# A change to a kernel

A Trainium2 kernel in Tile. Each change is traced through the code before it is run; then its result is given, and at the end why.

## The inputs

The reference program's inputs, by name, type and shape:

~~~text
x: float32 [1250, 512]
src: int32 [40000]
dst: int32 [40000]
L0_gnn_W_self: float32 [512, 512]
L0_gnn_W_neigh: float32 [512, 512]
L0_gnn_b: float32 [512]
L0_ffn_Wr_sp: float32 [512, 8]
L0_ffn_br_sp: float32 [8]
L0_ffn_Wr_fq: float32 [512, 8]
L0_ffn_br_fq: float32 [8]
L0_ffn_Ws1: float32 [512, 256]
L0_ffn_bs1: float32 [256]
L0_ffn_Ws2: float32 [256, 512]
L0_ffn_bs2: float32 [512]
L0_ffn_W1_sp: float32 [8, 512, 256]
L0_ffn_b1_sp: float32 [8, 256]
L0_ffn_W2_sp: float32 [8, 256, 512]
L0_ffn_b2_sp: float32 [8, 512]
L0_ffn_W1_fq: float32 [8, 512, 256]
L0_ffn_b1_fq: float32 [8, 256]
L0_ffn_W2_fq: float32 [8, 256, 512]
L0_ffn_b2_fq: float32 [8, 512]
L1_gnn_Wk: float32 [512, 256]
L1_gnn_bk: float32 [256]
L1_gnn_Wq: float32 [512, 256]
L1_gnn_bq: float32 [256]
L1_gnn_Wv: float32 [512, 256]
L1_gnn_bv: float32 [256]
L1_gnn_Wa: float32 [256, 512]
L1_gnn_ba: float32 [512]
L1_gnn_Wf: float32 [512, 512]
L1_gnn_bf: float32 [512]
L1_ffn_W_gate: float32 [512, 8]
L1_ffn_b_gate: float32 [8]
L1_ffn_W_thr: float32 [512, 1]
L1_ffn_b_thr: float32 [1]
L1_ffn_W_exp: float32 [8, 512, 512]
L1_ffn_b_exp: float32 [8, 512]
~~~

## The kernel

This version passes the check below. Parts that the changes do not touch are left out, as marked.

~~~python
from contextlib import ExitStack
import concourse.bass as bass
import concourse.tile as tile
from concourse import mybir
from concourse.bass import ds
from concourse.masks import make_identity
from concourse._compat import with_exitstack
FP = mybir.dt.float32
FR = mybir.dt.float32r
HP = mybir.dt.float16
I32 = mybir.dt.int32
U16 = mybir.dt.uint16
AF = mybir.ActivationFunctionType
OP = mybir.AluOpType
AX = mybir.AxisListType
PE = mybir.EngineType.PE
ACT = mybir.EngineType.Activation
DVE = mybir.EngineType.DVE
N = 1250
D = 512
E = 8
H = 8
DK = 32
NE = 40000
TP = 125
NT = N // TP
KD = D // 128
# ... lines 28 to 33 stand in the diff
NP = 1256
GE = 500
NG = NE // GE
GC = GE // TP
EC = NE // TP
CW = 14
W = 44
NC = N + W
BEHIND = 1
NSTEP = 2 * KD + NT * (2 * KD + 1)
MAGIC = 1.5 * 2.0 ** 23
@with_exitstack
def kernel_body(ctx: ExitStack, tc: tile.TileContext, a: dict, out: bass.AP):
    nc = tc.nc
    PS = bass.MemoryType.PSUM
    const = ctx.enter_context(tc.tile_pool(name="const", bufs=1))
    persist = ctx.enter_context(tc.tile_pool(name="persist", bufs=1))
    dram = ctx.enter_context(tc.tile_pool(name="dram", bufs=1, space=bass.MemoryType.DRAM))
    stage = ctx.enter_context(tc.tile_pool(name="stage", bufs=2))
    small = ctx.enter_context(tc.tile_pool(name="small", bufs=3))
    xnp = ctx.enter_context(tc.tile_pool(name="xnp", bufs=2))
    def tok(i):
        return slice(i * TP, (i + 1) * TP)
    def wide(i):
        return slice(i * TP, i * TP + 128)
    def split(hi, lo, src, engine=nc.vector):
        nc.scalar.copy(hi, src)
        engine.tensor_tensor(lo, src, hi.bitcast(FP), OP.subtract)
    def fill(s, *parts):
        at, shapes = 0, []
        for m in parts:
            k, c = m.shape[0] // 128, m.shape[1]
            nc.sync.dma_start(s[:, at:at + k * c].rearrange("p (k c) -> p k c", k=k),
                              m.rearrange("(k p) c -> p k c", p=128))
            shapes.append((at, k, c))
            at += k * c
        return s, shapes
    def fetch(stage, *parts):
        return fill(stage.tile([128, KD * D], FP, name="ws", tag="ws"), *parts)
    def halves(fetched, pool, which=None, first=0, by_pool=False):
        s, shapes = fetched
        r = []
        for q, (at, k, c) in enumerate(shapes):
            if which in (None, q):
                hi, lo = (pool.tile([128, k, c], FR, name=f"{n}{first + q}", tag=f"{n}{first + q}") for n in ("wh", "wl"))
                split(hi, lo, s[:, at:at + k * c].rearrange("p (k c) -> p k c", k=k), nc.gpsimd if by_pool else nc.vector)
                r.append((hi, lo))
        return r
    def mm3(ps, lhs, rhs, start=True, stop=True):
        n = len(lhs)
        for q, ((lh, ll), (rh, rl)) in enumerate(zip(lhs, rhs)):
            nc.tensor.matmul(ps, lh, rh, start=start and q == 0, stop=False)
            nc.tensor.matmul(ps, lh, rl, start=False, stop=False)
            nc.tensor.matmul(ps, ll, rh, start=False, stop=stop and q == n - 1)
    ident = const.tile([128, 128], FP, name="ident")
    make_identity(nc, ident)
    eps = const.tile([TP, 1], FP, name="eps")
    nc.gpsimd.memset(eps, EPS)
    identr = const.tile([128, 128], FR, name="identr")
# ... lines 93 to 99 stand in the diff
    def clear(q):
        b = OV + 4 * q
        nc.sync.dma_start(Ysd[b * 128:(b + 4) * 128, :].rearrange("(p b) (h c) -> p (b h) c", p=128, h=2),
                          zeros[:, None, :].to_broadcast([128, 8, D // 2]))
    nc.sync.dma_start(xnd[N:, :].rearrange("p (h c) -> p h c", h=2), zeros[:NU * 256 - N, None, :].to_broadcast([NU * 256 - N, 2, D // 2]))
    wr = const.tile([128, KD, 2, E], FP, name="wr")
    br = const.tile([TP, 2, E], FP, name="br")
    for s, n in enumerate(("sp", "fq")):
        nc.sync.dma_start(wr[:, :, s, :], a[f"L0_ffn_Wr_{n}"].rearrange("(k p) e -> p k e", p=128))
        nc.sync.dma_start(br[:, s, :], a[f"L0_ffn_br_{n}"][None, :].to_broadcast([TP, E]))
    lgt = const.tile([TP, S, E], FP, name="lgt")
    slot_i = const.tile([TP, S], I32, name="slot_i")
    gate = const.tile([TP, S], FP, name="gate")
    dif = const.tile([TP, S, E], FP, name="dif")
    O = const.tile([TP, NT + 1, 2 * E], HP, name="O")
    nc.gpsimd.memset(O[:, NT, :], 0.0)
    e_i = const.tile([TP, E], I32, name="e_i")
    nc.gpsimd.iota(e_i, pattern=[[1, E]], base=0, channel_multiplier=0)
# ... lines 118 to 124 left out
    def scales(mv, i=None):
        both = small.tile([TP, 2], FP, name="both") if i is None else kept[:, i, :]
        rstd, shift = both[:, 0:1], both[:, 1:2]
        nc.vector.reciprocal(rstd, mv[:, 1:2])
        nc.vector.scalar_tensor_tensor(shift, mv[:, 0:1], -1.0, rstd, op0=OP.mult, op1=OP.mult)
# ... lines 130 to 132 left out
    def normed(i, scales, by_vector=False, pool=None):
        xn = (pool or xnp).tile([TP, D], FP, name="xn")
        if by_vector:
            nc.vector.tensor_scalar(xn, x[:, i, :], scales[0], scales[1], op0=OP.mult, op1=OP.add)
            return xn
        nc.scalar.activation(xn, x[:, i, :], AF.Identity, bias=scales[1], scale=scales[0])
        return xn
    def transposed(hi, lo, src, psum):
        pt = psum.tile([128, KD, TP], FP, name="pt", tag="sm")
        for k in range(KD):
            nc.tensor.transpose(pt[:, k, :], src[:, k * 128:(k + 1) * 128], ident[:TP, :TP])
        split(hi, lo, pt)
# ... lines 145 to 154 left out
    def features(r, psum):
        pt = psum.tile([128, KD, TP + 1], FR, name="ptr", tag="sm")
# ... lines 157 to 159 left out
    def spread(i, rows, xt, psum):
        xn = normed(i, stats(i))
# ... lines 162 to 166 left out
            r = psum.tile([128, KD, TP], FP, name="pt", tag="sm")
# ... lines 168 to 190 left out
    def sm(psum, name):
        return psum.tile([128, BANK], FP, name=name, tag="sm")
    regs = const.tile([1, NG * GC + 1], I32, name="regs")
    gctx = ExitStack()
# ... lines 195 to 197 left out
    pre = pre_ctx.enter_context(tc.tile_pool(name="pre", bufs=1))
# ... lines 199 to 202 left out
    nc.gpsimd.iota(ci, pattern=[[1, NT * CW]], base=0, channel_multiplier=0)
# ... lines 204 to 211 left out
    fetched = [fetch(stage, a[n]) for n in ("W_neighT", "W_selfT")]
# ... lines 213 to 216 left out
    with gctx as ph:
        pss = ph.enter_context(tc.tile_pool(name="pss", bufs=4, space=PS))
# ... lines 219 to 251 left out
        hi = pre.tile([NG, GE], FP, name="hi")
        nc.vector.tensor_scalar(hi, ids_i[:, 0, :], 1.0 / TP, -0.496, op0=OP.mult, op1=OP.add)
        nc.vector.tensor_scalar(hi, hi, MAGIC, MAGIC, op0=OP.add, op1=OP.subtract)
        lo = pre.tile([NG, GE], FP, name="lo")
        nc.vector.scalar_tensor_tensor(lo, hi, -float(TP), ids_i[:, 0, :], op0=OP.mult, op1=OP.add)
        nc.vector.scalar_tensor_tensor(dl, hi, float(CW), dl, op0=OP.mult, op1=OP.add)
# ... lines 258 to 264 left out
        wp = ph.enter_context(tc.tile_pool(name="wp", bufs=2))
# ... lines 266 to 268 left out
        def prepared(i):
            xn = normed(i, stats(i))
# ... lines 271 to 276 left out
        def steps():
            ws = []
            for f in fetched:
                hi, lo = (wp.tile([128, KD, D], FR, name=n, tag=n) for n in ("wh", "wl"))
                for k in range(KD):
                    part = f[0][:, k * D:(k + 1) * D]
# ... lines 283 to 316 left out
        bad_v = nc.values_load(regs[0:1, NG * GC:], min_val=0, max_val=1,
                               skip_runtime_bounds_check_because="an indicator")
        with tc.If(bad_v == 0) as cond:
            with ExitStack() as arm:
                with tc.tile_pool(name="oh", bufs=4) as oh, \
                        tc.tile_pool(name="psc", bufs=4, space=PS) as psc:
# ... lines 323 to 367 left out
                with tc.tile_pool(name="ctp", bufs=2) as ctp, tc.tile_pool(name="psct", bufs=4, space=PS) as psct:
# ... lines 369 to 396 left out
        with cond.Else():
            with ExitStack() as arm:
                cp = arm.enter_context(tc.tile_pool(name="scp", bufs=1))
                psc = arm.enter_context(tc.tile_pool(name="spsc", bufs=1, space=PS))
# ... lines 401 to 413 left out
                oh = arm.enter_context(tc.tile_pool(name="soh", bufs=2))
# ... lines 415 to 451 left out
    def stacked_rows(pool, rows, name):
        n = sum(r.shape[0] for r in rows)
        s = xnp.tile([n, D], FP, name="stk", tag="xn")
        at = 0
        for r in rows:
            nc.sync.dma_start(s[at:at + r.shape[0]], r)
            at += r.shape[0]
        t = pool.tile([96, D], FR, name=name)
        nc.vector.memset(t.bitcast(FP), 0.0)
        for q in (0, 64):
            nc.scalar.copy(t[q:q + n], s)
        nc.vector.tensor_tensor(t[32:32 + n], s, t[:n].bitcast(FP), OP.subtract)
        return t
    def stacked_gates(pool, G, n, psum, name):
        t = pool.tile([96, NP], FR, name=name)
        nc.gpsimd.memset(t.bitcast(FP), 0.0)
        for i0 in range(0, NT, 4):
            ni = min(4, NT - i0)
            pt = psum.tile([128, BANK], FP, name="ptg", tag="sm")
            for i in range(ni):
                nc.tensor.transpose(pt[:n, tok(i)], G[:, i0 + i, :], ident[:TP, :TP])
            src, c = pt[:n, :ni * TP], slice(i0 * TP, (i0 + ni) * TP)
            for q in range(2):
                nc.scalar.copy(t[32 * q:32 * q + n, c], src)
            nc.vector.tensor_tensor(t[64:64 + n, c], src, t[:n, c].bitcast(FP), OP.subtract)
        return t
    MID = 3
    bctx, psctx, wqctx = ExitStack(), ExitStack(), ExitStack()
    bp = bctx.enter_context(tc.tile_pool(name="bp", bufs=1))
    pss = psctx.enter_context(tc.tile_pool(name="bps", bufs=8, space=PS))
    with ExitStack() as ph:
        stage2 = ph.enter_context(tc.tile_pool(name="bstage", bufs=2))
        stages = [stage2, stage2, stage, stage]
        ep = ph.enter_context(tc.tile_pool(name="ep", bufs=2))
        b1 = bp.tile([128, 2 * E + 1, 2], FP, name="b1")
        nc.sync.dma_start(b1, a["b1_rows"].rearrange("e p m -> p e m"))
        list_i = bp.tile([128, NB], I32, name="list_i")
        regs2 = bp.tile([1, 9], I32, name="regs2")
        hsh, hsl = (bp.tile([128, 2, NU * 256], FR, name=n) for n in ("hsh", "hsl"))
        def rows_of(cols):
            xg = ep.tile([128, 2, D], FR, name="xg", tag="xg", bufs=4)
            for q in range(2):
                nc.gpsimd.indirect_dma_start(xg[:, q, :].bitcast(FP), None, xnd[:, :],
                                             bass.IndirectOffsetOnAxis(ap=cols[:, q:q + 1], axis=0))
            return xg
        def turned(xg):
            xs = [ep.tile([128, KD, 256], FR, name=f"xs{q}", tag=f"xs{q}") for q in range(2)]
            for b in range(2):
                pt = pss.tile([128, KD, 128], FR, name="ptx", tag="sm")
                for k in range(KD):
                    nc.tensor.transpose(pt[:, k, :], xg[:, b, k * 128:(k + 1) * 128], identr)
                split(*(t[:, :, b * 128:(b + 1) * 128] for t in xs), pt.bitcast(FP))
            return xs
        def first_product(xs, w1, bias, h=None, lo=nc.vector):
# ... lines 506 to 527 left out
            xg = ep.tile([128, 2, D], FR, name="xg", tag="xg", bufs=4)
# ... lines 529 to 545 left out
        fp = fr.enter_context(tc.tile_pool(name="fp", bufs=1))
        with tc.high_priority():
# ... lines 548 to 554 left out
            cols = room[:, 128:256]
            nc.vector.tensor_copy(cols, cols_i)
            ones, below = (room[:, 256 + 64 * q:256 + 64 * (q + 1)].bitcast(HP)[:, :TP] for q in range(2))
            nc.gpsimd.memset(ones, 1.0)
            nc.gpsimd.affine_select(below, ones, pattern=[[1, TP]], compare_op=OP.is_gt, fill=0.0,
                                    base=0, channel_multiplier=-1)
            tri = room[:, 384:640].rearrange("p (e f) -> p e f", e=2 * E)
            nc.gpsimd.memset(tri, 1.0)
            nc.gpsimd.affine_select(tri, tri, pattern=[[1, 2 * E], [-1, 2 * E]], compare_op=OP.is_ge, fill=0.0,
                                    base=0, channel_multiplier=0)
            node_i = room[:, 640:640 + S].bitcast(I32)
            nc.gpsimd.iota(node_i, pattern=[[TP, NT], [0, 2]], base=0, channel_multiplier=1)
            node = room[:, 680:680 + S // 2].bitcast(HP)
# ... lines 568 to 580 left out
        with tc.high_priority():
            O8 = O[:, :NT].rearrange("p i (s e) -> p (i s) e", s=2)
            pr = pss.tile([TP, NT + 1, 2 * E], FP, name="prk", tag="sm")
# ... lines 584 to 587 left out
            rank = fp.tile([TP, S], FP, name="rank")
# ... lines 589 to 591 left out
            blk = fp.tile([TP, S], FP, name="blk")
            nc.vector.tensor_scalar(blk, rank, 1.0 / 128, -0.498, op0=OP.mult, op1=OP.add)
            nc.vector.tensor_scalar(blk, blk, MAGIC, MAGIC, op0=OP.add, op1=OP.subtract)
            row = fp.tile([TP, S], HP, name="row")
            nc.vector.scalar_tensor_tensor(row, blk, -128.0, rank, op0=OP.mult, op1=OP.add)
            more = fp.tile([TP, 2 * E], FP, name="more")
# ... lines 598 to 600 left out
            tm = fp.tile([TP, 2 * E, 2 * E], FP, name="tm")
            nc.vector.tensor_tensor(tm, tri, more[:, None, :].to_broadcast([TP, 2 * E, 2 * E]), OP.mult)
            ends = fp.tile([TP, 2 * E], FP, name="ends")
# ... lines 604 to 610 left out
            first = fp.tile([TP, 2, S], FP, name="first")
# ... lines 612 to 619 left out
            blkh = fp.tile([TP, S], HP, name="blkh")
            nc.vector.tensor_tensor(blkh, blk, far, OP.add)
            R = fp.tile([TP, 128, S], HP, name="R")
            nc.vector.tensor_tensor(R, colsS, row[:, None, :].to_broadcast([TP, 128, S]), OP.is_equal)
            B = fp.tile([TP, NB, S], HP, name="B")
# ... lines 625 to 632 left out
        with tc.high_priority(2000):
            pli = pss.tile([128, NB], FP, name="pli", tag="sm")
# ... lines 635 to 637 left out
            own = fp.tile([1, 8, 2 * E], FP, name="own")
            nc.vector.tensor_tensor(own, ends[0:1, None, :].to_broadcast([1, 8, 2 * E]),
                                    cols[0:1, :8, None].to_broadcast([1, 8, 2 * E]), OP.is_le)
            num = fp.tile([1, 9], FP, name="num")
# ... lines 642 to 649 left out
        def biases():
# ... lines 651 to 654 left out
            G = fp.tile([TP, NT, 2 * E + 1], FP, name="G")
# ... lines 656 to 666 left out
        why = dict(min_val=0, skip_runtime_bounds_check_because="clamped above")
# ... lines 668 to 670 left out
        def weights(z):
            st = stages[z % 4]
            if order[z] is None:
                return of_any(nc.values_load(regs2[0:1, 1:2], engines=SPe, max_val=2 * E - 1, **why), st)
            return early[z] if z in early else fetch(st, a["W1_all"][order[z]], a["W2_all"][order[z]]), b1[:, order[z] + 1, :]
        def bring(z):
            return weights(z) + (rows_of(list_i[:, block(z):block(z) + 2]),)
        def gather(i):
            yg = ep.tile([TP, D], FP, name="yg", tag="yg", bufs=2)
# ... lines 680 to 683 left out
        got = [bring(z) for z in range(3)]
        def first(z):
            xs = turned(got[z][2])
            w1, = halves(got[z][0], ep, 0, by_pool=z == 0)
            return lambda: first_product(xs, w1, got[z][1])
        nxt = first(0)
        n_ov = nc.values_load(regs2[0:1, 0:1], max_val=8, **why)
        with tc.For_i(1, n_ov, 1) as k:
            ex = nc.values_load(regs2[0:1, ds(k + 1, 1)], engines=SPe, max_val=2 * E - 1, **why)
            f, bias = of_any(ex, stage)
            cur = ep.tile([128, 2], I32, name="cur", tag="cur")
# ... lines 695 to 699 left out
        nxt = first(1)
        n = len(order)
        done = 0
        for z in range(n):
# ... lines 704 to 708 left out
            if z + 2 < n:
                nxt = first(z + 2)
            second_product(h, w2, Ysd[block(z) * 128:(block(z) + 2) * 128, :])
            h = h1
            if z == 2:
                Gs, b2s = biases()
                fr.close()
                wq = wqctx.enter_context(tc.tile_pool(name="wq", bufs=1, side="right"))
            if z == n - 4:
                f_qk = fetch(stage2, a["L1_gnn_Wq"], a["L1_gnn_Wk"])
            if z == n - 3:
                f_v = fetch(stage, a["L1_gnn_Wv"])
            if z == n - 1:
                wqk = halves(f_qk, wq, by_pool=True)
                wv, = halves(f_v, wq, first=2, by_pool=True)
# ... lines 724 to 730 left out
    THIRDS = [(0, 500, 4), (500, 500, 4), (1000, 250, 2)]
    COLS = [500, 500, 256]
    Qd = dram.tile([2, H * DK, NP], FP, name="Qd")
    Kd = dram.tile([2, H * DK, NP], FP, name="Kd")
    dend = dram.tile([2, 2, 2, 2000], FP, name="dend")
    actx = ExitStack()
    QSs, CTs, num, den, oT, o1 = {}, {}, {}, {}, {}, {}
    def queries(t, pr):
        c0, n, _ = THIRDS[t]
        q = ap.tile([96, 2, BANK], FR, name="QS", tag="QS")
        if COLS[t] > n:
            nc.gpsimd.memset(q[:, :, n:COLS[t]].bitcast(FP), 0.0)
        for z, h in enumerate((0, 0, 1)):
            nc.sync.dma_start(q[z * DK:(z + 1) * DK, :, :n].bitcast(FP),
                              Qd[h, pr * 64:(pr + 1) * 64, c0:c0 + n].rearrange("(h p) c -> p h c", p=DK))
        return q
    with ExitStack() as fr:
        f2 = fr.enter_context(tc.tile_pool(name="df2", bufs=3, side="right"))
        fp = fr.enter_context(tc.tile_pool(name="dfp", bufs=1, side="right"))
# ... lines 750 to 752 left out
        bv = fp.tile([TP, H * DK], FP, name="bv")
        nc.sync.dma_start(bv, a["L1_gnn_bv"][None, :].to_broadcast([TP, H * DK]))
        xTh, xTl = (fp.tile([128, KD, NP], FR, name=n) for n in ("dxTh", "dxTl"))
        for t in (xTh, xTl):
            nc.gpsimd.memset(t[:, :, N:].bitcast(FP), 0.0)
        ready, parts, last = {}, {}, []
        def in_order(r):
            last[:] = [r.ins]
# ... lines 761 to 767 stand in the diff
                parts[i], r = sums(i)
            in_order(r)
        def normal(i):
            with tc.issue_after(last[0]):
                rstd, shift = scales(parts[i])
                one = f2.tile([TP, 1], FP, name="one")
                r = nc.vector.tensor_scalar(one, rstd, 1.0, None, op0=OP.add)
            in_order(r)
            ready[i] = normed(i, (rstd, shift), pool=f2)
            nc.scalar.activation(x[:, i, :], x[:, i, :], AF.Identity, bias=shift, scale=one)
        def queries_keys(t, q, m):
            c0, n, _ = THIRDS[t]
            w = COLS[t]
            c = slice(c0, c0 + n)
            dst = (Qd, Kd)[q]
            f = slice(m * 128, (m + 1) * 128)
            p = sm(pss, "pqk")
            mm3(p[:, :w], [(wqk[q][0][:, k, f], wqk[q][1][:, k, f]) for k in range(KD)],
                [(xTh[:, k, c0:c0 + w], xTl[:, k, c0:c0 + w]) for k in range(KD)])
            hi, lo = (f2.tile([128, 500], FR, name=nm)[:, :n] for nm in ("qh", "ql"))
            b = bqk[:, q, m:m + 1]
            nc.scalar.activation(hi, p[:, :n], AF.Identity, bias=b)
            nc.vector.scalar_tensor_tensor(lo, p[:, :n], b, hi.bitcast(FP), op0=OP.add, op1=OP.subtract)
            for z, s in enumerate((hi, lo)):
                nc.sync.dma_start(dst[z, f, c], s.bitcast(FP))
# ... lines 793 to 796 left out
        def values(i):
            p = sm(pss, "pv")
            mm3(p[:, :H * DK], [(xTh[:, k, wide(i)], xTl[:, k, wide(i)]) for k in range(KD)],
                [(wv[0][:, k, :], wv[1][:, k, :]) for k in range(KD)])
            pairs = dict(q=2, d=DK)
            nc.vector.tensor_tensor(V[:, i, :, 0::2, :], p[:TP, :H * DK].rearrange("p (h q d) -> p h q d", **pairs),
                                    bv.rearrange("p (h q d) -> p h q d", **pairs), OP.add)
        def turn(i):
            transposed(xTh[:, :, tok(i)], xTl[:, :, tok(i)], ready[i], pss)
        def front(names):
            for n in names.split():
# ... lines 808 to 814 left out
                elif k == "t":
                    turn(i)
# ... lines 817 to 822 left out
        bctx.close()
        ap = actx.enter_context(tc.tile_pool(name="ap", bufs=2))
        KS = ap.tile([96, H, NP], FR, name="KS", bufs=1)
        nc.gpsimd.memset(KS[:, :, N:].bitcast(FP), 0.0)
        V = ap.tile([TP, NT, H // 2, 3, DK], FP, name="V", bufs=1)
        nc.gpsimd.memset(V[:, :, :, 1, :], 1.0)
        front("v0 v1 k00 v2 t4 a7 b6 k01 v3 t5 a8 b7 q00 v4 t6 a9 b8 q01 v5 t7")
        QSs[0, 0] = queries(0, 0)
        front("b9 k10 v6 t8 k11 v7 t9 k20 k21 v8 v9")
# ... lines 832 to 838 stand in the diff
    pso = lctx.enter_context(tc.tile_pool(name="dpso", bufs=2, space=PS))
    def counts(t, j):
        c0, n, _ = THIRDS[t]
        ct = ap.tile([TP, 500], U16, name="ct", tag="ct", bufs=11)
        nc.sync.dma_start(ct[:, :n], CTd[j, :, c0:c0 + n])
        return ct
    steps = [(t, pr, j) for t in range(3) for pr in range(H // 2) for j in range(NT)]
    for j in range(NT):
        CTs[0, j] = counts(0, j)
    whole = {n: [e1.tile([128, k, D], FR, name=f"{n}{q}") for q in range(2)] for n, k in (("wa", 2), ("wf", KD))}
    wa, wf = whole["wa"], whole["wf"]
    def part(w, f, k):
        src = f[0][:, k * D:(k + 1) * D]
        nc.vector.tensor_copy(w[0][:, k, :], src)
        nc.gpsimd.tensor_tensor(w[1][:, k, :], src, w[0][:, k, :].bitcast(FP), OP.subtract)
# ... lines 854 to 856 left out
    bf = e1.tile([TP, D], FP, name="bf")
    nc.sync.dma_start(bf, a["L1_gnn_bf"][None, :].to_broadcast([TP, D]))
    def score(s):
        t, pr, j = steps[s]
        c0, n, _ = THIRDS[t]
        if j == 2:
            nxt = (t, pr + 1) if pr < 3 else (t + 1, 0)
            if nxt[0] < 3:
                QSs[nxt] = queries(*nxt)
        if pr == 3 and t < 2 and j >= 2:
            CTs[t + 1, j - 2] = counts(t + 1, j - 2)
        if pr == 0 and t > 0 and j < 2:
            CTs[t, 8 + j] = counts(t, 8 + j)
        p = psc.tile([128, 2, BANK], FP, name="sc")
        w = COLS[t]
        for q in range(2):
            nc.tensor.matmul(p[:, q, :w], KS[:, 2 * pr + q, wide(j)], QSs[t, pr][:, q, :w], start=True, stop=True)
        ex = ex_pool.tile([TP, 2, BANK], FP, name="ex", tag="ex")
        nc.scalar.activation(ex[:, :, :n], p[:TP, :, :n], AF.Exp, scale=float(DK) ** -0.5)
        nc.vector.scalar_tensor_tensor(ex[:, :, :n], ex[:, :, :n], 3.0e38,
                                       CTs[t, j][:, None, :n].to_broadcast([TP, 2, n]), op0=OP.min, op1=OP.mult)
        return ex
    def weighed(t, pr, po):
        n = THIRDS[t][1]
        m = pr // 2
        if pr % 2 == 0:
            num[m] = e1.tile([128, 500], FP, name=f"num{m}", tag="num", bufs=2)
            den[m] = e1.tile([128, 500], FP, name=f"den{m}", tag="den", bufs=2)
        for q in range(2):
            r = slice((pr % 2 * 2 + q) * DK, (pr % 2 * 2 + q + 1) * DK)
            v, w = (po[(3 * q + z) * DK:(3 * q + z + 1) * DK, :n] for z in (0, 1 - 2 * q))
            nc.scalar.activation(num[m][r, :n], v, AF.Relu)
            if t < 2:
                nc.scalar.copy(den[m][r, :n], w)
                nc.sync.dma_start(dend[0, t, m, None, (2 * (pr % 2) + q) * 500:(2 * (pr % 2) + q + 1) * 500], den[m][r, :n][:1])
            else:
                nc.vector.tensor_scalar(den[m][r, :n], w, 1.2e-38, None, op0=OP.max)
    def shares(t, m):
# ... lines 895 to 900 stand in the diff
            nc.vector.tensor_scalar(sq, sq, 1.2e-38, None, op0=OP.max)
            nc.vector.reciprocal(sq, sq)
            nc.sync.dma_start(dend[1, t, m].rearrange("(a b) -> a b", b=16), sq)
            for h in range(4):
                nc.sync.dma_start(den[m][h * DK:(h + 1) * DK], dend[1, t, m, None, h * 500:(h + 1) * 500].to_broadcast([DK, 500]))
            nc.gpsimd.tensor_tensor(num[m], num[m], den[m], OP.mult)
        else:
            nc.vector.reciprocal(den[m][:, :n], den[m][:, :n])
            nc.vector.tensor_tensor(num[m][:, :n], num[m][:, :n], den[m][:, :n], OP.mult)
        nc.scalar.copy(oT[t][0][:, m, :n], num[m][:, :n])
        (nc.gpsimd if t < 2 else nc.vector).tensor_tensor(
            oT[t][1][:, m, :n], num[m][:, :n], oT[t][0][:, m, :n].bitcast(FP), OP.subtract)
    def out_a(t, f, bank):
        n, w = THIRDS[t][1], COLS[t]
        if f == 0:
            o1[t] = [e1.tile([128, KD, 504], FR, name=f"o1{q}", tag=f"o1{q}") for q in range(2)]
            for o in o1[t]:
# ... lines 918 to 926 stand in the diff
        nc.gpsimd.tensor_tensor(lo, g[:, :n], hi.bitcast(FP), OP.subtract)
    def out_f(t, u, bank):
        i = THIRDS[t][0] // TP + u
# ... lines 930 to 941 stand in the diff
    later = []
    for s, (t, pr, j) in enumerate(steps):
        if s == 8:
            f_a = fetch(stage, a["L1_gnn_Wa"])
            f_f = fetch(stage, a["L1_gnn_Wf"])
# ... lines 947 to 952 stand in the diff
        if j == 0:
            po = bank("po")
        for q in range(2):
            nc.tensor.matmul(po[q * 64:(q + 1) * 64, :n], V[:, j, pr, q:q + 2, :], exs[s][:, q, :n],
                             start=(j == 0), stop=(j == NT - 1))
        del exs[s]
        if j == NT - 1:
            weighed(t, pr, po)
            if pr % 2:
                shares(t, pr // 2)
# ... lines 963 to 1061 stand in the diff
    import concourse.bacc as _bacc
    import concourse.tile as _tile
    from concourse import mybir as _mybir
    from concourse.bass_utils import run_bass_kernel_spmd as _run
    v = {n: _np.asarray(x) for n, x in inputs.items()}
    def cols(b):
        return b.reshape(b.shape[0], -1, 128).transpose(2, 0, 1)
    v["W_selfT"] = v.pop("L0_gnn_W_self").T
    v["W_neighT"] = v.pop("L0_gnn_W_neigh").T
    v["b1_rows"] = cols(_np.concatenate(
        [v.pop("L0_ffn_bs1")[None], v.pop("L0_ffn_b1_sp"), v.pop("L0_ffn_b1_fq")])).transpose(1, 0, 2)
    for q in (1, 2):
        v[f"W{q}_all"] = _np.concatenate([v.pop(f"L0_ffn_W{q}_{s}") for s in ("sp", "fq")])
    for n in ("bq", "bk", "ba"):
        v[f"{n}_cols"] = cols(v.pop(f"L1_gnn_{n}")[None])[:, 0]
    nc = _bacc.Bacc("TRN2", target_bir_lowering=False, num_devices=1)
    arrays, args = {}, {}
    for name, x in v.items():
        x = _np.ascontiguousarray(x)
        arrays[f"in_{name}_dram"] = x
        args[name] = nc.dram_tensor(f"in_{name}_dram", x.shape, _mybir.dt.from_np(x.dtype),
# ... lines 1083 to 1088 left out
~~~

## The check

Each version is built for the chip and then run in the instruction-level simulator with its race detector on. The run must end, and the outputs must be finite and agree with the reference within bounds. A version can fail by a data race, a semaphore race, a deadlock, NaN or inf, wrong values, a read of memory that it has not written, or a refusal by the build. The simulator fills memory that was never written with NaN and refuses most reads of bytes that still belong to an earlier tile. Tile gives a tile its slot at its first write; tiles of one tag take their slots in the order in which the code first writes them, while other ready work may be reordered; a deadlock over slots is found when the kernel is built.

## Change 1, to the kernel above

~~~diff
--- before.py
+++ after.py
@@ -28,6 +28,8 @@
 S = 2 * NT
 OV = 2 * E
 NB = OV + 16 + 2 * E
+SE = E - 2
+XB, XS = NT, 5
 EPS = 1e-5
 BANK = 512
 NU = 5
@@ -93,7 +95,7 @@
     nc.vector.tensor_copy(identr, ident)
     x = persist.tile([TP, NT, D], FP, name="x")
     kept = const.tile([TP, NT, 2], FP, name="kept")
-    Ysd = dram.tile([NB * 128, D], FP, name="Ysd")
+    Ysd = dram.tile([SE * XB * 128, D], FP, name="Ysd")
     xnd = dram.tile([NU * 256, D], FP, name="xnd")
     zeros = const.tile([128, D // 2], FP, name="zeros")
     nc.vector.memset(zeros, 0.0)
@@ -761,7 +763,7 @@
         def summed(i):
             yg = f2.tile([TP, D], FP, name="yg")
             c = 2 * i + 1
-            nc.gpsimd.indirect_dma_start(yg, None, Ysd[:, :],
+            nc.gpsimd.indirect_dma_start(yg, None, Ysd[:NB * 128, :],
                                          bass.IndirectOffsetOnAxis(ap=slot_i[:, c:c + 1], axis=0))
             with tc.issue_after(last[0]) if last else ExitStack():
                 nc.vector.scalar_tensor_tensor(x[:, i, :], yg, gate[:, c:c + 1], x[:, i, :], op0=OP.mult, op1=OP.add)
@@ -832,7 +834,8 @@
         front("q10 q11 q20 q21")
     psctx.close()
     wqctx.close()
-    octx, lctx = ExitStack(), ExitStack()
+    octx, lctx, gctx = ExitStack(), ExitStack(), ExitStack()
+    gc = gctx.enter_context(tc.tile_pool(name="gc", bufs=1, side="right"))
     e1 = octx.enter_context(tc.tile_pool(name="de1", bufs=1, side="right"))
     e2 = octx.enter_context(tc.tile_pool(name="de2", bufs=2, side="right"))
     psc = lctx.enter_context(tc.tile_pool(name="dpsc", bufs=3, space=PS))
@@ -895,6 +898,9 @@
         n = THIRDS[t][1]
         if m == 0:
             oT[t] = [e1.tile([128, 2, 500], FR, name=f"oT{q}", tag=f"oT{q}") for q in range(2)]
+            if COLS[t] > n:
+                for o in oT[t]:
+                    nc.gpsimd.memset(o[:, :, n:COLS[t]].bitcast(FP), 0.0)
         if t < 2:
             sq = e2.tile([TP, 16], FP, name="sq", tag="sq")
             nc.sync.dma_start(sq, dend[0, t, m].rearrange("(a b) -> a b", b=16))
@@ -918,9 +924,9 @@
                 nc.gpsimd.memset(o[:, :, n:n + 4].bitcast(FP), 0.0)
         p = bank("pa")
         fs = slice(f * 128, (f + 1) * 128)
-        mm3(p[:, :n], [(wa[0][:, m, fs], wa[1][:, m, fs]) for m in range(2)],
-            [(oT[t][0][:, m, :n], oT[t][1][:, m, :n]) for m in range(2)])
-        g = e2.tile([128, 500], FP, name="g1", tag="g1")
+        mm3(p[:, :w], [(wa[0][:, m, fs], wa[1][:, m, fs]) for m in range(2)],
+            [(oT[t][0][:, m, :w], oT[t][1][:, m, :w]) for m in range(2)])
+        g = e2.tile([128, D], FP, name="g1", tag="gr", bufs=3)
         nc.scalar.activation(g[:, :n], p[:, :n], AF.Relu, bias=ba[:, f:f + 1])
         hi, lo = (o[:, f, :n] for o in o1[t])
         nc.vector.tensor_copy(hi, g[:, :n])
@@ -930,12 +936,47 @@
         p = bank("pf")
         mm3(p, [tuple(o[:, k, u * TP:u * TP + 128] for o in o1[t]) for k in range(KD)],
             [(wf[0][:, k, :], wf[1][:, k, :]) for k in range(KD)])
-        r = e2.tile([TP, D], FP, name="r", tag="r")
+        r = e2.tile([TP, D], FP, name="r", tag="gr", bufs=3)
         nc.vector.tensor_tensor(r, p[:TP], bf, OP.add)
         nc.vector.scalar_tensor_tensor(x[:, i, :], r, 0.0, x[:, i, :], op0=OP.max, op1=OP.add)
         stats(i, True)
     def bank(name):
         return pso.tile([128, BANK], FP, name=name, tag="po")
+    E1 = E + 2
+    def prepared_gates():
+        g = {}
+        s = gc.tile([128, KD, E1], FP, name="wg_s")
+        nc.gpsimd.memset(s[:, :, E:], 0.0)
+        nc.sync.dma_start(s[:, :, :E], a["L1_ffn_W_gate"].rearrange("(k p) e -> p k e", p=128))
+        nc.sync.dma_start(s[:, :, E:E + 1], a["L1_ffn_W_thr"].rearrange("(k p) e -> p k e", p=128))
+        g["w"] = [gc.tile([128, KD, E1], FR, name=f"wg{q}") for q in range(2)]
+        nc.vector.tensor_copy(g["w"][0], s)
+        nc.gpsimd.tensor_tensor(g["w"][1], s, g["w"][0].bitcast(FP), OP.subtract)
+        g["b"] = gc.tile([TP, E1], FP, name="bg")
+        nc.gpsimd.memset(g["b"], 0.0)
+        nc.sync.dma_start(g["b"][:, :E], a["L1_ffn_b_gate"][None, :].to_broadcast([TP, E]))
+        nc.sync.dma_start(g["b"][:, E:E + 1], a["L1_ffn_b_thr"][None, :].to_broadcast([TP, 1]))
+        ints = gc.tile([TP, 128], I32, name="gints")
+        nc.gpsimd.iota(ints, pattern=[[1, 128]], base=0, channel_multiplier=0)
+        g["cols"] = gc.tile([TP, 128], FP, name="gcols")
+        nc.vector.tensor_copy(g["cols"], ints)
+        g["colsh"] = gc.tile([TP, 128], HP, name="gcolsh")
+        nc.vector.tensor_copy(g["colsh"], ints)
+        g["cols1"] = gc.tile([TP, 128], HP, name="gcols1")
+        nc.vector.tensor_scalar(g["cols1"], g["cols"], 1.0, None, op0=OP.add)
+        nint = gc.tile([TP, NT], I32, name="nint")
+        nc.gpsimd.iota(nint, pattern=[[TP, NT]], base=0, channel_multiplier=1)
+        g["node"] = gc.tile([TP, NT], HP, name="gnode")
+        nc.vector.tensor_copy(g["node"], nint)
+        g["ones"], g["below"] = (gc.tile([TP, TP], HP, name=f"g{n}") for n in ("ones", "below"))
+        nc.gpsimd.memset(g["ones"], 1.0)
+        nc.gpsimd.affine_select(g["below"], g["ones"], pattern=[[1, TP]], compare_op=OP.is_gt, fill=0.0,
+                                base=0, channel_multiplier=-1)
+        g["tri"] = gc.tile([1, SE, SE], FP, name="gtri")
+        nc.gpsimd.memset(g["tri"], 1.0)
+        nc.gpsimd.affine_select(g["tri"], g["tri"], pattern=[[1, SE], [-1, SE]], compare_op=OP.is_ge, fill=0.0,
+                                base=0, channel_multiplier=0)
+        return g
     AHEAD = 3
     ex_pool = lctx.enter_context(tc.tile_pool(name="dex", bufs=5))
     exs = {s: score(s) for s in range(AHEAD)}
@@ -947,6 +988,11 @@
             todo = [(wa, f_a, k) for k in range(2)] + [(wf, f_f, k) for k in range(KD)]
         if s % 4 == 3 and s > 12 and todo:
             part(*todo.pop(0))
+        if s in (40, 45, 50):
+            clear((NB - OV) // 4 + (s - 40) // 5)
+        if s == 50:
+            gs = prepared_gates()
+            w_next = [fetch(stage, a["L1_ffn_W_exp"][e]) for e in range(2)]
         if s + AHEAD < len(steps):
             exs[s + AHEAD] = score(s + AHEAD)
         n = THIRDS[t][1]
@@ -963,99 +1009,233 @@
             if later:
                 for fn, u in later.pop(0):
                     fn(tt, u, bank)
-            if pr == 3:
+            if pr == 3 and t < 2:
                 later = [[]] * t + [[(out_a, f) for f in range(KD)], [(out_f, u) for u in range(2)],
                                     [(out_f, u) for u in range(2, THIRDS[t][2])]]
                 tt = t
-    for part in later:
-        for fn, u in part:
-            fn(tt, u, bank)
     lctx.close()
     actx.close()
-    octx.close()
+    xn2d = dram.tile([N, D], FP, name="xn2d")
     with ExitStack() as ph:
         lp = ph.enter_context(tc.tile_pool(name="lp", bufs=1))
         wp = ph.enter_context(tc.tile_pool(name="lwp", bufs=2))
+        fx = ph.enter_context(tc.tile_pool(name="fx", bufs=3))
         pss = ph.enter_context(tc.tile_pool(name="lps", bufs=8, space=PS))
-        fetched = [fetch(stage, a["L1_ffn_W_exp"][e]) for e in range(2)]
-        E1 = E + 1
-        wg_s = lp.tile([128, KD, E1], FP, name="wg_s")
-        nc.sync.dma_start(wg_s[:, :, :E], a["L1_ffn_W_gate"].rearrange("(k p) e -> p k e", p=128))
-        nc.sync.dma_start(wg_s[:, :, E:], a["L1_ffn_W_thr"].rearrange("(k p) e -> p k e", p=128))
-        wg = [lp.tile([128, (KD - 1) * E1 + 128], FR, name=f"wg{q}") for q in range(2)]
-        for t in wg:
-            nc.gpsimd.memset(t[:, KD * E1:].bitcast(FP), 0.0)
-        split(wg[0][:, :KD * E1], wg[1][:, :KD * E1], wg_s.rearrange("p k e -> p (k e)"))
-        bg = lp.tile([TP, E1], FP, name="bg")
-        nc.sync.dma_start(bg[:, :E], a["L1_ffn_b_gate"][None, :].to_broadcast([TP, E]))
-        nc.sync.dma_start(bg[:, E:], a["L1_ffn_b_thr"][None, :].to_broadcast([TP, 1]))
-        bexp = stacked_rows(lp, [a["L1_ffn_b_exp"]], "bexp")
         xTh, xTl = (lp.tile([128, KD, NP], FR, name=n) for n in ("gxTh", "gxTl"))
         for t in (xTh, xTl):
             nc.gpsimd.memset(t[:, :, N:].bitcast(FP), 0.0)
-        lgT = lp.tile([E1, NP], FP, name="glgT")
-        def gates(c0):
-            p = sm(pss, "pg")
-            mm3(p[:, :418], [tuple(t[:, k * E1:k * E1 + 128] for t in wg) for k in range(KD)],
-                [(xTh[:, k, c0:c0 + 418], xTl[:, k, c0:c0 + 418]) for k in range(KD)])
-            nc.scalar.copy(lgT[:, c0:c0 + 418], p[:E1, :418])
-        fx = ph.enter_context(tc.tile_pool(name="fx", bufs=3))
-        for i in range(NT):
+        W1 = lp.tile([TP, NT, E1], FP, name="W1")
+        G = lp.tile([TP, NT, E], FP, name="gG")
+        O = lp.tile([TP, NT + 1, SE], HP, name="gO")
+        nc.gpsimd.memset(O[:, NT, :], 0.0)
+        def weights(f):
+            hi, lo = (wp.tile([128, KD, D], FR, name=n, tag=n) for n in ("wh", "wl"))
+            for k in range(KD):
+                src = f[0][:, k * D:(k + 1) * D]
+                nc.vector.tensor_copy(hi[:, k, :], src)
+                nc.gpsimd.tensor_tensor(lo[:, k, :], src, hi[:, k, :].bitcast(FP), OP.subtract)
+            return hi, lo
+        def turn(i):
             xn = normed(i, (kept[:, i, 0:1], kept[:, i, 1:2]), i % 2, fx)
+            nc.sync.dma_start(xn2d[tok(i), :], xn)
             transposed(xTh[:, :, tok(i)], xTl[:, :, tok(i)], xn, pss)
-            if i == 1:
-                w = halves(fetched[0], wp)[0]
-            if i in (3, 6, 9):
-                gates((i // 3 - 1) * 418)
-        pl = pss.tile([TP, NT, E1], FP, name="gpl", tag="sm")
-        for i in range(NT):
-            nc.tensor.transpose(pl[:, i, :], lgT[:, tok(i)], ident[:E1, :E1])
-        W1 = lp.tile([TP, NT, E1], FP, name="W1")
-        nc.vector.tensor_tensor(W1, pl, bg[:, None].to_broadcast([TP, NT, E1]), OP.add)
-        mx = lp.tile([TP, NT], FP, name="gmx")
-        wide8 = [TP, NT, E]
-        nc.vector.tensor_reduce(mx, W1[:, :, :E], AX.X, OP.max)
-        nc.vector.tensor_tensor(W1[:, :, :E], W1[:, :, :E], mx[:, :, None].to_broadcast(wide8), OP.subtract)
-        nc.vector.tensor_scalar(W1[:, :, E:], W1[:, :, E:], -1.0, None, op0=OP.mult)
-        nc.scalar.activation(W1, W1, AF.Exp)
-        den = lp.tile([TP, NT], FP, name="gden")
-        nc.vector.tensor_reduce(den, W1[:, :, :E], AX.X, OP.add)
-        nc.vector.reciprocal(den, den)
-        thr = lp.tile([TP, NT], FP, name="thr")
-        nc.vector.tensor_scalar(thr[:, :, None], W1[:, :, E:], 1.0, None, op0=OP.add)
-        nc.vector.reciprocal(thr, thr)
-        nc.vector.tensor_scalar(thr, thr, 0.25, None, op0=OP.mult)
-        G = lp.tile([TP, NT, E], FP, name="gG")
-        nc.vector.tensor_tensor(G, W1[:, :, :E], den[:, :, None].to_broadcast(wide8), OP.mult)
-        nc.vector.tensor_tensor(G, G, thr[:, :, None].to_broadcast(wide8), OP.subtract)
-        nc.vector.tensor_scalar(G, G, 0.0, None, op0=OP.max)
-        nc.vector.tensor_reduce(den, G, AX.X, OP.add)
-        nc.vector.scalar_tensor_tensor(den, den, 0.0, den, op0=OP.is_equal, op1=OP.add)
-        nc.vector.reciprocal(den, den)
-        nc.vector.tensor_tensor(G, G, den[:, :, None].to_broadcast(wide8), OP.mult)
-        def expert(e, w, i):
+        def logits(i):
+            p = sm(pss, "plg")
+            mm3(p[:TP, :E1], [(xTh[:, k, tok(i)], xTl[:, k, tok(i)]) for k in range(KD)],
+                [(gs["w"][0][:, k, :], gs["w"][1][:, k, :]) for k in range(KD)])
+            nc.vector.tensor_tensor(W1[:, i, :], p[:TP, :E1], gs["b"], OP.add)
+        def gating(i0, i1):
+            t, n = slice(i0, i1), i1 - i0
+            w8 = [TP, n, E]
+            g, th = W1[:, t, :E], W1[:, t, E:E + 1]
+            mx, den = (lp.tile([TP, NT], FP, name=nm)[:, :n] for nm in (f"gmx{i0}", f"gden{i0}"))
+            nc.vector.tensor_reduce(mx, g, AX.X, OP.max)
+            nc.vector.tensor_tensor(g, g, mx[:, :, None].to_broadcast(w8), OP.subtract)
+            nc.vector.tensor_scalar(th, th, -1.0, None, op0=OP.mult)
+            nc.scalar.activation(W1[:, t], W1[:, t], AF.Exp)
+            nc.vector.tensor_reduce(den, g, AX.X, OP.add)
+            nc.vector.reciprocal(den, den)
+            nc.vector.tensor_scalar(th, th, 1.0, None, op0=OP.add)
+            nc.vector.reciprocal(th, th)
+            nc.vector.tensor_scalar(th, th, 0.25, None, op0=OP.mult)
+            gg = G[:, t]
+            nc.vector.tensor_tensor(gg, g, den[:, :, None].to_broadcast(w8), OP.mult)
+            nc.vector.tensor_tensor(gg, gg, th.to_broadcast(w8), OP.subtract)
+            nc.vector.tensor_scalar(gg, gg, 0.0, None, op0=OP.max)
+            nc.vector.tensor_scalar(O[:, t], gg[:, :, 1:1 + SE], 0.0, None, op0=OP.is_gt)
+            nc.vector.tensor_reduce(den, gg, AX.X, OP.add)
+            nc.vector.scalar_tensor_tensor(den, den, 0.0, den, op0=OP.is_equal, op1=OP.add)
+            nc.vector.reciprocal(den, den)
+            nc.vector.tensor_tensor(gg, gg, den[:, :, None].to_broadcast(w8), OP.mult)
+        def free_bank(name):
+            return sm(pss, name)
+        def dense(e, w, i):
             p = sm(pss, "pe")
             mm3(p, [(xTh[:, k, wide(i)], xTl[:, k, wide(i)]) for k in range(KD)],
                 [(w[0][:, k, :], w[1][:, k, :]) for k in range(KD)])
             nc.vector.scalar_tensor_tensor(x[:, i, :], p[:TP], G[:, i, e:e + 1], x[:, i, :], op0=OP.mult, op1=OP.add)
-        for e in range(E):
-            if e + 1 < E:
-                if e > 0:
-                    fetched.append(fetch(stage, a["L1_ffn_W_exp"][e + 1]))
+        w = weights(w_next[0])
+        turn(0)
+        turn(1)
+        for i in range(8):
+            if i + 2 < 8:
+                turn(i + 2)
+            logits(i)
+            if 2 <= i < 6:
+                out_a(2, i - 2, free_bank)
+        dense_done = 0
+        out_f(2, 0, free_bank)
+        out_f(2, 1, free_bank)
+        gating(0, 8)
+        dense(0, w, 0)
+        turn(8)
+        turn(9)
+        dense(0, w, 1)
+        logits(8)
+        logits(9)
+        gating(8, 10)
+        octx.close()
+        qp = ph.enter_context(tc.tile_pool(name="gq", bufs=1))
+        q2 = ph.enter_context(tc.tile_pool(name="gq2", bufs=2))
+        shape = [TP, NT, SE]
+        pr = pss.tile([TP, NT + 1, SE], FP, name="gprk", tag="sm")
+        nc.tensor.matmul(pr, gs["below"], O, start=True, stop=False)
+        for i in range(NT):
+            nc.tensor.matmul(pr[:, i + 1:], gs["ones"], O[:, i:i + 1, :].to_broadcast([TP, NT - i, SE]),
+                             start=False, stop=(i == NT - 1))
+        rank = qp.tile(shape, FP, name="grank")
+        nc.vector.tensor_copy(rank, pr[:, :NT])
+        blk = qp.tile(shape, FP, name="gblk")
+        nc.vector.tensor_scalar(blk, rank, 1.0 / 128, -0.498, op0=OP.mult, op1=OP.add)
+        nc.vector.tensor_scalar(blk, blk, MAGIC, MAGIC, op0=OP.add, op1=OP.subtract)
+        row = qp.tile(shape, FP, name="grow")
+        nc.vector.scalar_tensor_tensor(row, blk, -128.0, rank, op0=OP.mult, op1=OP.add)
+        row1 = qp.tile(shape, HP, name="grow1")
+        nc.vector.scalar_tensor_tensor(row1, row, 1.0, O[:, :NT], op0=OP.add, op1=OP.mult)
+        blkh = qp.tile(shape, HP, name="gblkh")
+        nc.vector.tensor_copy(blkh, blk)
+        B = qp.tile([TP, NT, SE, XB], HP, name="gB")
+        nc.vector.tensor_tensor(B, gs["colsh"][:, None, None, :XB].to_broadcast([TP, NT, SE, XB]),
+                                blkh[:, :, :, None].to_broadcast([TP, NT, SE, XB]), OP.is_equal)
+        nc.vector.tensor_tensor(B, B, gs["node"][:, :, None, None].to_broadcast([TP, NT, SE, XB]), OP.mult)
+        list_i = qp.tile([128, SE * XB], I32, name="glist")
+        pli = pss.tile([128, SE * XB], FP, name="gpli", tag="sm")
+        def rows_list(e):
+            R = q2.tile([TP, NT, 128], HP, name="gR")
+            nc.vector.tensor_tensor(R, gs["cols1"][:, None, :].to_broadcast([TP, NT, 128]),
+                                    row1[:, :, e, None].to_broadcast([TP, NT, 128]), OP.is_equal)
+            c = slice(e * XB, (e + 1) * XB)
             for i in range(NT):
-                expert(e, w, i)
-                if i == 2 and e + 1 < E:
-                    nxt = halves(fetched[e + 1], wp)[0]
-                if e == E - 1:
-                    nc.sync.dma_start(out[tok(i), :], x[:, i, :])
-            if e == 0:
-                Gs = stacked_gates(lp, G, E, pss, "gGs")
-            if e == 1:
-                for i in range(NT):
-                    p = sm(pss, "pb")
-                    nc.tensor.matmul(p, Gs[:, wide(i)], bexp, start=True, stop=True)
-                    nc.vector.tensor_tensor(x[:, i, :], x[:, i, :], p[:TP], OP.add)
-            w = nxt
+                nc.tensor.matmul(pli[:, c], R[:, i, :], B[:, i, e, :], start=(i == 0), stop=(i == NT - 1))
+            nc.vector.tensor_copy(list_i[:, c], pli[:, c])
+        rows_list(0)
+        dense(0, w, 2)
+        slots = qp.tile(shape, FP, name="gslots")
+        nc.vector.scalar_tensor_tensor(slots, rank, -1.0, O[:, :NT], op0=OP.add, op1=OP.add)
+        first = qp.tile([TP, SE], FP, name="gfirst")
+        nc.vector.tensor_scalar(first, gs["cols"][:, :SE], XB * 128.0, None, op0=OP.mult)
+        place = qp.tile(shape, I32, name="gplace")
+        nc.vector.scalar_tensor_tensor(place, slots, 0.0, first[:, None, :].to_broadcast(shape), op0=OP.max, op1=OP.add)
+        MAXB = SE * (XB - XS)
+        more = qp.tile([1, SE], FP, name="gmore")
+        nc.vector.tensor_scalar(more, pr[0:1, NT], XS * 128.0, 1.0 / 128, op0=OP.max, op1=OP.mult)
+        nc.vector.tensor_scalar(more, more, 0.496 - XS, MAGIC, op0=OP.add, op1=OP.add)
+        nc.vector.tensor_scalar(more, more, MAGIC, None, op0=OP.subtract)
+        tm = qp.tile([1, SE, SE], FP, name="gtm")
+        nc.vector.tensor_tensor(tm, gs["tri"], more[:, None, :].to_broadcast([1, SE, SE]), OP.mult)
+        ends = qp.tile([1, SE], FP, name="gends")
+        nc.vector.tensor_reduce(ends, tm, AX.X, OP.add)
+        own = qp.tile([1, MAXB, SE], FP, name="gown")
+        nc.vector.tensor_tensor(own, ends[:, None, :].to_broadcast([1, MAXB, SE]),
+                                gs["cols"][0:1, :MAXB, None].to_broadcast([1, MAXB, SE]), OP.is_le)
+        num = qp.tile([1, 1 + 2 * MAXB], FP, name="gnum")
+        nc.vector.tensor_copy(num[:, 0:1], ends[:, SE - 1:])
+        ex, un = num[:, 1:1 + MAXB], num[:, 1 + MAXB:]
+        nc.vector.tensor_reduce(ex, own, AX.X, OP.add)
+        nc.vector.tensor_tensor(own, own, more[:, None, :].to_broadcast([1, MAXB, SE]), OP.mult)
+        nc.vector.tensor_reduce(un, own, AX.X, OP.add)
+        nc.vector.tensor_tensor(un, gs["cols"][0:1, :MAXB], un, OP.subtract)
+        nc.vector.scalar_tensor_tensor(un, ex, float(XB), un, op0=OP.mult, op1=OP.add)
+        nc.vector.tensor_scalar(un, un, float(XS), SE * XB - 1.0, op0=OP.add, op1=OP.min)
+        nc.vector.tensor_scalar(ex, ex, SE - 1.0, None, op0=OP.min)
+        regs3 = qp.tile([1, 1 + 2 * MAXB], I32, name="regs3")
+        nc.vector.tensor_copy(regs3, num)
+        def rows_of(col):
+            xg = q2.tile([128, D], FR, name="gxg", tag="gxg", bufs=7)
+            nc.gpsimd.indirect_dma_start(xg.bitcast(FP), None, xn2d[:, :], bass.IndirectOffsetOnAxis(ap=col, axis=0))
+            return xg
+        def turned(xg):
+            pt = pss.tile([128, KD, 128], FR, name="gptx", tag="sm")
+            for k in range(KD):
+                nc.tensor.transpose(pt[:, k, :], xg[:, k * 128:(k + 1) * 128], identr)
+            xs = [q2.tile([128, KD, 128], FR, name=f"gxs{q}", tag=f"gxs{q}", bufs=3) for q in range(2)]
+            split(*xs, pt.bitcast(FP))
+            return xs
+        def product(xs, w, dst):
+            p = sm(pss, "pe")
+            mm3(p, [(xs[0][:, k, :], xs[1][:, k, :]) for k in range(KD)], [(w[0][:, k, :], w[1][:, k, :]) for k in range(KD)])
+            y = q2.tile([128, D], FP, name="gy", tag="gy", bufs=3)
+            nc.scalar.copy(y, p)
+            nc.sync.dma_start(dst, y)
+        def combine(e, i):
+            yg = q2.tile([TP, D], FP, name="gyg", tag="gyg", bufs=4)
+            nc.gpsimd.indirect_dma_start(yg, None, Ysd[:(e + 1) * XB * 128, :],
+                                         bass.IndirectOffsetOnAxis(ap=place[:, i, e:e + 1], axis=0))
+            nc.vector.scalar_tensor_tensor(x[:, i, :], yg, G[:, i, e + 1:e + 2], x[:, i, :], op0=OP.mult, op1=OP.add)
+        got = [rows_of(list_i[:, b:b + 1]) for b in range(XS)]
+        for e in range(1, SE):
+            rows_list(e)
+            dense(0, w, e + 2)
+        w_cur = weights(w_next[1])
+        w_next.append(fetch(stage, a["L1_ffn_W_exp"][2]))
+        Gs = stacked_gates(qp, G, E, pss, "gGs")
+        bexp = stacked_rows(qp, [a["L1_ffn_b_exp"]], "bexp")
+        for i in range(SE + 2, NT):
+            dense(0, w, i)
+        nxt = turned(got.pop(0))
+        why = dict(min_val=0, skip_runtime_bounds_check_because="clamped above")
+        n_ov = nc.values_load(regs3[0:1, 0:1], max_val=MAXB, **why)
+        with tc.For_i(0, n_ov, 1) as k:
+            ex = nc.values_load(regs3[0:1, ds(k + 1, 1)], engines=[mybir.EngineType.SP], max_val=SE - 1, **why)
+            un = nc.values_load(regs3[0:1, ds(k + 1 + MAXB, 1)], engines=[mybir.EngineType.SP, DVE], max_val=SE * XB - 1, **why)
+            f = fetch(stage, a["L1_ffn_W_exp"][ds(ex + 1, 1)].rearrange("o r c -> (o r) c"))
+            cur = q2.tile([128, 1], I32, name="gcur", tag="gcur")
+            nc.vector.tensor_copy(cur, list_i[:, ds(un, 1)])
+            product(turned(rows_of(cur)), weights(f), Ysd[ds(un * 128, 128), :])
+        waiting = []
+        for e in range(SE):
+            for b in range(XS):
+                at = e * XS + b
+                q = at + 5
+                if q < SE * XS:
+                    c = q // XS * XB + q % XS
+                    got.append(rows_of(list_i[:, c:c + 1]))
+                cur = nxt
+                if at + 1 < SE * XS:
+                    nxt = turned(got.pop(0))
+                product(cur, w_cur, Ysd[(e * XB + b) * 128:(e * XB + b + 1) * 128, :])
+                for _ in range(2):
+                    if waiting:
+                        combine(*waiting.pop(0))
+                if b == 1:
+                    w_after = weights(w_next[e + 2])
+                    if e + 3 < E:
+                        w_next.append(fetch(stage, a["L1_ffn_W_exp"][e + 3]))
+                if b == 2 and e > 0:
+                    waiting += [(e - 1, i) for i in range(NT)]
+            w_cur = w_after
+            for i in range(2 * e, min(NT, 2 * e + 2)):
+                p = sm(pss, "pb")
+                nc.tensor.matmul(p, Gs[:, wide(i)], bexp, start=True, stop=True)
+                nc.vector.tensor_tensor(x[:, i, :], x[:, i, :], p[:TP], OP.add)
+        waiting += [(SE - 1, i) for i in range(NT)]
+        waiting.sort(key=lambda t: t[1])
+        for i in range(NT):
+            while waiting and waiting[0][1] <= i:
+                combine(*waiting.pop(0))
+            dense(E - 1, w_cur, i)
+            nc.sync.dma_start(out[tok(i), :], x[:, i, :])
+    gctx.close()
 _OUT = (N, D)
 def kernel(**inputs):
     import numpy as _np
~~~

### Trace

1. Hunks in order.
 - Constants SE=6, XB=10, XS=5.
 - `Ysd` grows to 6*10*128 = 7680 rows. `summed` gathers from its first 48*128 = 6144 rows.
 - New right-side pool `gc`, opened under `e1` and `e2`.
 - `shares` memsets columns 250..255 of both `oT` tiles at t=2.
 - `out_a` uses width `w`. Tags `g1` and `r` merge into `gr` with 3 buffers.
 - `prepared_gates`, three more `clear` calls, and early fetches of W_exp 0 and 1 at s=50.
 - The t=2 output products move into the last phase, before `octx.close()`.
 - That phase becomes: experts 0 and 7 dense, experts 1..6 through lists, gathers, an overflow loop and combines.

2. `clear((NB - OV) // 4 + (s - 40) // 5)`: NB=48 and OV=16 give q = 8, 9, 10, so b = 48, 52, 56. The last call ends at block 60, row 7680, exactly the tensor's end. `zeros` is in `const` and still live.

3. Space in the attention phase, in bytes per partition, each tile rounded to 32.
 - Printed const tiles 5664, `x` 20480, `stage` 16384, `xnp` 4096, `small` about 500: 47124.
 - `ap`: KS 40192, V 15360, QS 8192, ct 11*1024 = 11264: 75008.
 - `dex`: 20480.
 - `e1`: wa 8192, wf 16384, bf 2048, oT 8000, o1 16128, num and den 8064: 58816.
 - `e2`: 6144 + 128 = 6272.
 - `gc`: 480+64+512+512+256+256+64+32+256+256+160 = 2848.
 - The total is 210548 against about 212992 (224 KiB less 16 KiB, per the Trainium skill's SBUF page). Net growth is 2848 - 1984 = 864. Some small tiles sit in unseen lines, so about 2.4 KB of slack is likely but not proved.

4. Last phase. Base 47124, xT pair 40192, `wp` 32768, `fx` 6144, small ones about 1000, right side 67936: about 195 KB before `octx` closes. Afterwards `qp` is about 11 KB and `q2` is 5120+14336+12288+6144+8192, about 46 KB, replacing 65 KB. It fits. On the right `gc` lies below `e1`/`e2`, so closing `octx` first is stack order. PSUM is 3*2+2 = 8 banks, then `lps` takes 8 after `lctx.close()`.

5. Can the new memset of `oT[2]` deadlock? At t=2, pr=1, `shares` comes before the popped `out_a(1, f)`, which reads `oT[1]` under the same one-slot tag. The memset is the first write and waits for those matmuls. They need `wa`, `oT[1]` and a `po` bank. Banks are freed by the ScalarE Relu, which needs a `gr` slot. With three `gr` slots, f=0,1,2 activate without any GpSimd work, and the matmul of f=3 needs only the bank of f=1. Even a GpSimd queue stuck behind the memset lets the readers finish. The following ScalarE copy into `oT[2]` also waits, but the Relus are other ready work that may be reordered past it. No cycle follows.

6. `p[:, :w]` at t=2 reads `oT[2]` columns 0..255: 250 written by the copies, six by the memset, for m=0 and 1. `o1[2]` reads reach 125+128 = 253, and `n:n + 4` covers to 254. `later` is empty after t=2, pr=3 (four pops: [], out_a, out_f, out_f), so `if pr == 3 and t < 2` drops nothing. `out_a(2, 0..3)` runs at i=2..5 and both `out_f(2, u)` run before `turn(8)`, so `kept[8]` and `kept[9]` exist.

7. Gate inputs: `s` has columns 8..9 zeroed, then column 8 loaded, and column 9 stays 0. The bias is treated alike. `logits(i)` has 125 stationary columns, 10 moving columns and output [125,10]; `W1` is thus fully written. Is a 125-column float32r stationary legal? The Trainium skill does not say it is forbidden; only the moving count seems delicate in this code (`TP + 1` for the FR transpose), and it is 10, even. Threshold: 0.25/(1+exp(-z)), as before.

8. Wide reads: `dense(0, w, 0)` reads columns 0..127, from turns 0 and 1. `dense(0,w,7)` reads turn 8. `wide(9)` ends at 1253, inside the memset tail. Dense indices are 0, 1, 2, 3..7, 8, 9: each once. G is gated before each.

9. Ranks: `below` counts p<f, and `ones` adds earlier tiles; `pr[:, i + 1:]` has 10-i rows, equal to the broadcast. Row 10 holds totals, since `O[:, NT]` is zero. blk: 127 gives 0.494 → 0, 128 gives 0.502 → 1, 1249 gives 9. `row1` is 0 if unselected, and `cols1` is 1..128, so only selected tokens match. Nodes to 1249 are exact in fp16. Padding entries become node 0, a valid row. Each `pli[:, c]` group finishes before the next starts, so clearing the bank's bits harms no open sum, and the already summed data stay.

10. Overflow: total 640 gives 0.496 → 0; 641 gives 0.504 → 1; 1250 gives 5.26 → 5. `ends` is the inclusive sum; `ex` counts ended experts; `un` = k - start + 10*ex + 5. For expert 0 with one extra block, k=0: ex=0, un=5, as wanted. `regs3` has 61 entries, and k+1+30 is at most 60. `un` is loaded on SP for the store and DVE for the list column, matching its users; `ex` only on SP.

11. Combine addresses: `place` = max(rank-1+O, 0) + e*1280. An unselected token points at the last selected row, or slot 0; both are written or cleared, and its gate is 0. The slice `[:(e + 1) * XB * 128]` ends where the next expert's stores begin, so the source stays tracked and disjoint. `Ysd` and `xn2d` are Tile DRAM tiles, so store-to-gather waits come from Tile.

12. Slots: `wh`/`wl` have two. Expert 0 ends before the loop, expert 1 stays in the second, and the loop uses the first. Then `w_after` takes it. `stage`: expert 2 holds one, the loop the other. w_next indices: e=0 uses 2 and appends 3; e=4 uses 6 and appends 7; e=5 uses 7, the dense tail. `gxg`: four pending plus one in the loop, of seven. `gxs`: `nxt` plus one, of three. Gather columns: q=5 gives c=10, q=29 gives c=54; all lists were made earlier.

13. `waiting`: ten entries added at b=2 of e≥1, two drained per block. At the end six from e=4 remain, plus ten for e=5, sorted by i and drained before each output. The bias product covers i = 0..9 for e=0..4. Every expert contributes once.

14. Weighing: no fault was found. The riskiest new access is the indirect read of `Ysd` in `combine`, closed by the `place` computation and the slice bound. Residual risks are the tight attention-phase space, unseen constants, and the 125-wide float32r stationary. The forecast is a pass.

Verdict before the run: it passes the check (chance of passing: 78 in 100).

### Result

The version passed the check.

## Why change 1 passed

A near version read memory that it had not written, or went out of bounds:

~~~text
RuntimeError: Attempt to read data for sbuf tensor gxTh_28368 (id: 4361) accessed memory that's potentially conflicting with
  - hsh_23886 (line 490, id: 3718)
  - KS_26280 (line 825, id: 4071)
~~~

From that version to this one (the hunks that bear on the fault; 9 others are left out):

~~~diff
--- before.py
+++ after.py
@@ -1041,5 +1042,5 @@
         def logits(i):
             p = sm(pss, "plg")
-            mm3(p[:, :E1], [(xTh[:, k, wide(i)], xTl[:, k, wide(i)]) for k in range(KD)],
+            mm3(p[:TP, :E1], [(xTh[:, k, tok(i)], xTl[:, k, tok(i)]) for k in range(KD)],
                 [(gs["w"][0][:, k, :], gs["w"][1][:, k, :]) for k in range(KD)])
             nc.vector.tensor_tensor(W1[:, i, :], p[:TP, :E1], gs["b"], OP.add)
~~~

The easiest break is the order of `turn` and `logits` around tile 7. In the loop `turn(i + 2)` runs only while `i + 2 < 8`, so `turn(8)` comes after `gating(0, 8)`. At i = 7 only columns 0 to 999 of `xTh` and the memset columns 1250 to 1255 are written. The passing line reads `xTh[:, k, tok(i)]`, columns 875 to 999, all from `turn(7)`.

The near version read `wide(i)`, columns 875 to 1002. Columns 1000 to 1002 get their first write from `turn(8)`, later in the code. Its message names `gxTh` and the earlier tiles `hsh` and `KS`, whose bytes lay there. It names no instruction; `logits(7)` is the likely reader. For i below 7 the next tile is already turned, and `dense(0, w, 7)` keeps `wide` but follows `turn(8)`.

The rule is the checker's, from the message: most reads of bytes still belonging to an earlier tile are refused, and here the read of `gxTh` was. The three extra columns would only feed output rows 125 to 127, which `p[:TP, :E1]` skips, so by the code a chip result would not change (not run).

Apart from this fault, the three added `clear` calls give written bytes to blocks 48 to 59, and so to those of them inside `Ysd[:(e + 1) * XB * 128, :]` that no overflow fills. Whether the version would fail without these calls is not run.

The trace in hindsight. The forecast was right. The real risk was passed by, though: step 7 notes "125 stationary columns" and asks only whether that is legal, never that `logits(7)` precedes `turn(8)`. Step 8 tests the wide reads of `dense` alone. Step 2 checks the bounds of the `clear` calls but not whether blocks 48 to 59 need them. Recounted and holding: about 210,500 bytes, about 2 KB to spare, 864 net growth, 61 entries in `regs3`, six combines left over from e = 4. Steps 3 and 4 rest partly on left-out tiles; the pass settles that space, the `oT` memset of step 5 and the 125-column stationary are accepted by the build and simulator.

To carry over. When a 125-row tile is read through a 128-wide slice while its producer is issued in stages, check at each stage's last tile that the producer of the next tile's first columns already stands before the read.
